# A change to a kernel

A Trainium2 kernel in Tile for eight cores. Each change is traced through the code before it is run; then its result is given, and at the end why.

## The inputs

From the reference program:

~~~python
kernel_name = 'mk_sandwich_d2_jaxref_r8_d471f6'
~~~

The reference program's inputs, by name, type and shape, before any split over the cores:

~~~text
L0_attn_x: bfloat16 [2, 1024, 128]
L0_attn_Wq: bfloat16 [128, 128]
L0_attn_Wk: bfloat16 [128, 128]
L0_attn_Wv: bfloat16 [128, 128]
L0_attn_Wproj: bfloat16 [128, 128]
L0_attn_bproj: bfloat16 [128]
L0_attn_Wpre: bfloat16 [128, 128]
L0_attn_bpre: bfloat16 [128]
L0_attn_pi: bfloat16 [1]
L0_ffn_router_weight: bfloat16 [8, 128]
L0_ffn_ff_pre_act_weight: bfloat16 [8, 512, 128]
L0_ffn_gate_weight: bfloat16 [8, 512, 128]
L0_ffn_ff_post_act_weight: bfloat16 [8, 128, 512]
L1_attn_Wq: bfloat16 [128, 128]
L1_attn_Wk: bfloat16 [32, 128]
L1_attn_Wv: bfloat16 [32, 128]
L1_attn_Wo: bfloat16 [128, 128]
L1_attn_E: bfloat16 [255, 8]
L1_ffn_fc1_A: bfloat16 [32, 128, 64]
L1_ffn_fc1_B: bfloat16 [32, 64, 512]
L1_ffn_fc2_A: bfloat16 [32, 512, 64]
L1_ffn_fc2_B: bfloat16 [32, 64, 128]
L1_ffn_fc1_logits: bfloat16 [32]
L1_ffn_fc2_logits: bfloat16 [32]
~~~

## The kernel

This version passes the check below. Parts that the changes do not touch are left out, as marked.

~~~python
import numpy as np
import ml_dtypes
from concourse import mybir
import concourse.bass as bass
AF = mybir.ActivationFunctionType
OP = mybir.AluOpType
AX = mybir.AxisListType
f32 = mybir.dt.float32
bf = mybir.dt.bfloat16
ALL = ("core_a", "core_b", "hbm")
GROUPS = [list(range(8))]
RS8 = float(1.0 / np.sqrt(8.0))
def input_shard_spec():
    return {
        "L0_attn_x": ("core_a", ("core_b", "hbm"), None),
        "L0_ffn_ff_pre_act_weight": (ALL, None, None),
        "L0_ffn_gate_weight": (ALL, None, None),
        "L0_ffn_ff_post_act_weight": (ALL, None, None),
        "L1_ffn_fc1_B": (None, None, ALL),
        "L1_ffn_fc2_A": (None, ALL, None),
    }
def _consts():
    p = np.arange(128)
    cb = np.zeros((128, 144), np.float32)
    cb[:, :128] = np.eye(128)
    cb[:, 128:144] = (p[:, None] // 8) == np.arange(16)[None]
    ce = np.zeros((128, 1024), np.float32)
    v = np.arange(512)
    j = 254 - np.clip(v - 128, 0, 254)
    for half in range(2):
        ce[:, 512 * half:512 * (half + 1)] = (p[:, None] + 128 * half) == j[None]
    pc = np.zeros((8, 128, 8), np.float32)
    for r in range(8):
        qb = r % 4
        pc[r, :, 0] = qb == 0
        pc[r, :, 1] = qb != 0
        pc[r, :, 2] = qb == 3
        pc[r, :, 3] = qb != 3
        pc[r, :, 4] = 256 * r + p
        for rr in range(1, 4):
            pc[r, :, 4 + rr] = qb + rr >= 4
    return cb.astype(ml_dtypes.bfloat16), ce.astype(ml_dtypes.bfloat16), pc
def kernel(tc, ins, outs):
    nc = tc.nc
# ... lines 45 to 48 left out
    pc_d = nc.inline_tensor(pcn, name="cst_core")
    idf_d = nc.inline_tensor(np.eye(128, dtype=np.float32), name="cst_idf")
    io_d = nc.inline_tensor(np.arange(512, dtype=np.float32)[None], name="cst_iota")
    pid = nc.partition_id()
    qb = pid % 4
    bat = pid // 4
    slots = [None] + [bat * 4 + (qb + rr) % 4 for rr in range(1, 4)]
    with tc.sbuf_pool(name="sb", bufs=1) as sb, tc.psum_pool(name="ps", bufs=1) as ps, \
            tc.tile_pool(name="dr", bufs=1, space=bass.MemoryType.DRAM) as dr:
        def mm(dt=f32):
            n = 512 if dt == f32 else 1024
            return ps.tile([128, n], dt, name="mm", tag="mm", bufs=3)
        def big(dt=f32):
            n = 1024 if dt == f32 else 2048
            return ps.tile([128, n], dt, name="S", tag="S", bufs=2)
        def ob():
            return ps.tile([128, 512], f32, name="O", tag="O", bufs=1)
        def tmp(shape, dt, name, bufs=2):
            return sb.tile(shape, dt, name=name, tag=name, bufs=bufs)
        def gather(dst, src):
            with tc.collective(replica_groups=GROUPS, shared_outs=[dst], sems=1) as cc:
                (recv,) = cc.sems
                inc = cc.remote_dma_broadcast_einops(dst, src, remote_sem=recv, repeat="R p f -> S p R f")
                cc.wait_inc(recv, inc, acquire=[dst])
        X = sb.tile([128, 2, 128], bf, name="X")
        x = ins["L0_attn_x"]
        nc.sync.dma_start(out=X[:], in_=x[0].rearrange("(n p) c -> p n c", p=128))
        cb = sb.tile([128, 144], bf, name="cb")
        nc.scalar.dma_start(out=cb[:], in_=cb_d[:, :])
        ident = cb[:, 0:128]
        msk = cb[:, 128:144]
        W0 = {}
        for k, e in (("Wq", nc.sync), ("Wk", nc.scalar), ("Wpre", nc.sync), ("Wv", nc.scalar)):
            W0[k] = sb.tile([128, 128], bf, name="W0" + k)
            e.dma_start(out=W0[k][:], in_=ins["L0_attn_" + k][:, :])
        bpre_r = sb.tile([1, 128], bf, name="bpre_r")
        nc.sync.dma_start(out=bpre_r[:], in_=ins["L0_attn_bpre"][:].unsqueeze(0))
        pib = sb.tile([128, 1], bf, name="pib")
        nc.sync.dma_start(out=pib[:], in_=ins["L0_attn_pi"][:].partition_broadcast(128))
        EW = sb.tile([128, 3, 4, 128], bf, name="EW")
        for i, k in enumerate(("ff_pre_act_weight", "gate_weight")):
            nc.sync.dma_start(out=EW[:, i], in_=ins["L0_ffn_" + k][0].rearrange("(n p) c -> p n c", p=128))
        nc.sync.dma_start(out=EW[:, 2], in_=ins["L0_ffn_ff_post_act_weight"][0].rearrange("h (n c) -> h n c", n=4))
        W0["Wproj"] = sb.tile([128, 128], bf, name="W0Wproj")
        nc.sync.dma_start(out=W0["Wproj"][:], in_=ins["L0_attn_Wproj"][:, :])
        rw_s = sb.tile([8, 128], bf, name="rw_s")
        nc.sync.dma_start(out=rw_s[:], in_=ins["L0_ffn_router_weight"][:, :])
        pc = sb.tile([128, 8], f32, name="pc")
        nc.sync.dma_start(out=pc[:], in_=pc_d[bass.ds(pid, 1)].rearrange("a p c -> p (a c)"))
        brow = sb.tile([128, 128], bf, name="brow")
        idf = sb.tile([128, 128], f32, name="idf")
        L1w = {k: sb.tile([rows, 128], bf, name="L1" + k) for k, rows in (("Wq", 128), ("Wk", 32), ("Wv", 32), ("Wo", 128))}
        Es = sb.tile([128, 2, 8], bf, name="Es")
        ce = sb.tile([128, 1024], bf, name="ce")
        A1 = sb.tile([128, 32, 64], bf, name="A1")
        B1 = sb.tile([128, 16, 64], bf, name="B1")
        A2 = sb.tile([64, 32, 64], bf, name="A2")
        B2 = sb.tile([128, 16, 128], bf, name="B2")
        lg = sb.tile([128, 2, 32], bf, name="lg")
        def touch(dsts, src):
            for d in dsts:
                nc.gpsimd.tensor_copy(d, src)
        def loads_b(src):
            touch([brow[0:1, 0:1], idf[0:1, 0:1], ce[0:1, 0:1]] + [L1w[k][0:1, 0:1] for k in L1w] + [lg[0:1, 0, 0:1], lg[0:1, 1, 0:1]], src)
            nc.sync.dma_start(out=brow[:], in_=ins["L0_attn_bproj"][:].partition_broadcast(128))
            nc.sync.dma_start(out=idf[:], in_=idf_d[:, :])
            for i in (1, 2):
                nc.sync.dma_start(out=lg[:, i - 1], in_=ins["L1_ffn_fc%d_logits" % i][:].partition_broadcast(128))
            for k in L1w:
                nc.sync.dma_start(out=L1w[k][:], in_=ins["L1_attn_" + k][:, :])
            nc.gpsimd.memset(Es[:], 0.0)
            nc.sync.dma_start(out=Es[:, 0], in_=ins["L1_attn_E"][0:128, :])
            nc.sync.dma_start(out=Es[0:127, 1], in_=ins["L1_attn_E"][128:255, :])
            nc.sync.dma_start(out=ce[:], in_=ce_d[:, :])
        def loads_c(src):
            touch([A1[0:1, 0, 0:1], B1[0:1, 0, 0:1], A2[0:1, 0, 0:1], B2[0:1, 0, 0:1]], src)
            nc.sync.dma_start(out=A1[:], in_=ins["L1_ffn_fc1_A"].rearrange("p i r -> i p r"))
            nc.sync.dma_start(out=B1[:], in_=ins["L1_ffn_fc1_B"].rearrange("(n a) r f -> (a r) n f", a=2))
            nc.sync.dma_start(out=A2[:], in_=ins["L1_ffn_fc2_A"].rearrange("p f r -> f p r"))
            nc.sync.dma_start(out=B2[:], in_=ins["L1_ffn_fc2_B"].rearrange("(n a) r f -> (a r) n f", a=2))
        nhalf = sb.tile([128, 2], f32, name="nhalf")
        nc.gpsimd.memset(nhalf[:], -0.5)
        warm = sb.tile([128, 512], bf, name="warm")
        nc.vector.memset(warm[:], 0.0)
        ones = sb.tile([1, 512], bf, name="ones")
        nc.gpsimd.memset(ones[:], 1.0)
        def rstd(var, n):
            ve = tmp([128, n], f32, "ve%d" % n, 3)
            nc.vector.tensor_scalar(ve[:], var, 1e-5, None, OP.add)
            rs = tmp([128, n], f32, "rs%d" % n, 3)
            nc.gpsimd.tensor_tensor(rs[:], ve[:], nhalf[:, 0:n], OP.pow)
            return rs
        def ln_stats(src):
            st = tmp([128, 6], f32, "st", 3)
            nc.vector.bn_stats(st[:], src)
            mv = tmp([128, 2], f32, "mv", 3)
            nc.vector.bn_aggr(mv[:], st[:])
            return mv[:, 0:1], rstd(mv[:, 1:2], 1)[:]
        def layernorm(dst, src):
            m, r = ln_stats(src)
            nc.vector.tensor_scalar(dst, src, m, r, OP.subtract, OP.mult)
        def ln_res_ln(y, res, x_new, x_ln):
            m, r = ln_stats(y)
            z = tmp([128, 128], f32, "z_res", 3)
            nc.vector.scalar_tensor_tensor(z[:], y, r, res, OP.mult, OP.add)
            layernorm(x_ln, z[:])
            mr = tmp([128, 1], f32, "mr", 3)
            nc.gpsimd.tensor_tensor(mr[:], m, r, OP.mult)
            nc.gpsimd.tensor_scalar(x_new, z[:], mr[:], None, OP.subtract)
        def adv(g, n=1):
            for _ in range(n):
                next(g, None)
        def drain(*gens):
            gens = list(gens)
            while gens:
                for g in list(gens):
                    try:
                        next(g)
                    except StopIteration:
                        gens.remove(g)
        def gseq(*gens):
            for g in gens:
                yield from g
        ET = mybir.EngineType
        ms = tc.manual_schedule(engines={ET.PE, ET.DVE, ET.Pool})
        ms.__enter__()
        def heat(dst, n):
            for _ in range(n):
                nc.tensor.matmul(dst, warm[:, 0:128], warm[:, 0:dst.shape[-1]], start=True, stop=True)
        wp = ob()
        heat(wp[:], 12)
        st = sb.tile([128, 2, 6], f32, name="st2")
        mv = sb.tile([128, 2, 2], f32, name="mv2")
        for t in range(2):
            nc.vector.bn_stats(st[:, t], X[:, t])
        for t in range(2):
            nc.vector.bn_aggr(mv[:, t], st[:, t])
        rs2 = rstd(mv[:, :, 1], 2)
        mskf = sb.tile([128, 16], f32, name="mskf")
        nc.vector.tensor_copy(mskf[:], msk)
        xn = sb.tile([128, 2, 128], bf, name="xn")
        for t in range(2):
            nc.vector.tensor_scalar(xn[:, t], X[:, t], mv[:, t, 0:1], rs2[:, t:t + 1], OP.subtract, OP.mult)
        xnT = sb.tile([128, 4, 256], bf, name="xnT")
        p = mm(bf)
        for t in range(2):
# ... lines 195 to 197 left out
        xnA = sb.tile([128, 8, 256], bf, name="xnA")
        gather(xnA[:], xnT[:, 0])
        Va = sb.tile([128, 8, 16, 9], bf, name="Va0")
        nc.gpsimd.memset(Va[:, 0:2], 1.0)
        nc.gpsimd.memset(Va[:, 2:8], 1.0)
        pis = sb.tile([128, 1], f32, name="pis")
        kT = sb.tile([128, 4, 256], bf, name="kT0")
        preT = sb.tile([128, 4, 256], bf, name="preT")
        EL = sb.tile([128, 8, 256], bf, name="EL")
        qz = sb.tile([128, 16, 256], bf, name="qz0")
        qT = sb.tile([128, 256], bf, name="qT0")
        preqs = sb.tile([128, 256], bf, name="preqs")
        xno = sb.tile([128, 2, 128], f32, name="xno")
        resid = sb.tile([128, 2, 128], f32, name="resid")
        def qzb(quad, qt):
            for h in range(4 * quad, 4 * quad + 4):
                nc.vector.tensor_scalar(qz[:, h, qt * 128:(qt + 1) * 128], qT[:, qt * 128:(qt + 1) * 128], mskf[:, h:h + 1], None, OP.mult)
        def pre_mm(p, r):
            nc.tensor.matmul(p, bpre_r[:], ones[:, 0:256], start=True, stop=False)
            nc.tensor.matmul(p, W0["Wpre"][:], xnT[:, r], start=False, stop=True)
        def pre_act(p):
            th = tmp([128, 256], f32, "th", 2)
            nc.scalar.activation(th[:], p, AF.Tanh, scale=0.5)
            return th
        def pre_dve(p, th, r):
            nc.vector.scalar_tensor_tensor(preT[:, r], th[:], 1.0, p, OP.add, OP.mult)
        def v_mm(p, r):
            for t in range(2):
                nc.tensor.matmul(p[:, t * 128:(t + 1) * 128], xnT[:, r, t * 128:t * 128 + 128], W0["Wv"][:], start=True, stop=True)
        def v_dve(p, r):
            nc.vector.tensor_copy(Va[:, 2 * r:2 * r + 2, :, 0:8].rearrange("p n h d -> p (n h) d"), p[:, 0:256].rearrange("p (n d) -> p n d", d=8))
        def el_mm(p, r):
            for t in range(2):
                nc.tensor.matmul(p[:, t * 256:(t + 1) * 256], preT[:, r, t * 128:(t + 1) * 128], preT[:, 0], start=True, stop=True)
        def el_act(p, r):
            nc.scalar.activation(EL[:, 2 * r:2 * r + 2], p[:].rearrange("p (n q) -> p n q", n=2), AF.Exp, scale=pis[:])
        def rgen(r):
            p = mm()
            nc.tensor.matmul(p[:, 0:256], W0["Wk"][:], xnT[:, r], start=True, stop=True)
            pre_mm(p[:, 256:512], r)
            yield
            nc.vector.tensor_copy(kT[:, r], p[:, 0:256])
            th = pre_act(p[:, 256:512])
            yield
            pre_dve(p[:, 256:512], th, r)
            yield
            pv = mm()
            v_mm(pv, r)
            yield
            v_dve(pv, r)
            pe = mm()
            el_mm(pe, r)
            yield
            el_act(pe, r)
            yield
        pa = mm()
# ... lines 254 to 261 left out
        WTo = sb.tile([128, 3, 4, 128], bf, name="WTo")
        gmp = {}
        def gm_t(i):
            gmp[i] = mm(bf)
            for c in range(4):
                nc.tensor.transpose(gmp[i][:, c * 128:(c + 1) * 128], EW[:, i, c], ident)
        def gm_e(i, act):
            src = gmp[i][:, 0:512].rearrange("p (n c) -> p n c", n=4)
            if act:
                nc.scalar.copy(WTo[:, i], src)
            else:
                nc.vector.tensor_copy(WTo[:, i], src)
        gm_t(0)
        gm_e(0, True)
        qzb(0, 0)
        WA = sb.tile([128, 8, 1536], bf, name="WA")
        rwT = sb.tile([128, 8], f32, name="rwT")
        def g_router_w():
            p = mm(bf)
            nc.tensor.transpose(p[:, 0:8], rw_s[:], ident[0:8, 0:8])
            yield
            nc.vector.tensor_copy(rwT[:], p[:, 0:8])
        W1 = sb.tile([128, 4, 128], bf, name="W1")
        W2 = sb.tile([128, 4, 128], bf, name="W2")
        wse = []
        def g_l1ffn_lg():
            for i in range(2):
                mx = sb.tile([128, 1], f32, name="lmx%d" % i)
                nc.vector.reduce_max(mx[:], lg[:, i], AX.X)
                nmx = sb.tile([128, 1], f32, name="lnm%d" % i)
                nc.gpsimd.tensor_scalar(nmx[:], mx[:], -1.0, None, OP.mult)
                yield
                ex = sb.tile([128, 32], f32, name="lex%d" % i)
                sm = sb.tile([128, 1], f32, name="lsm%d" % i)
                nc.scalar.activation(ex[:], lg[:, i], AF.Exp, bias=nmx[:], accum_out=sm[:])
                yield
                rc = sb.tile([128, 1], f32, name="lrc%d" % i)
                nc.vector.reciprocal(rc[:], sm[:])
                w = sb.tile([128, 16], f32, name="lw%d" % i)
                e2 = ex[:].rearrange("p (n a) -> p n a", a=2)
                for a in range(2):
                    s = slice(64 * a, 64 * a + 64)
                    nc.gpsimd.tensor_scalar(w[s, :], e2[s, :, a], rc[s, :], None, OP.mult)
                wse.append(w)
                yield
        W12 = sb.tile([128, 8, 128], bf, name="W12")
        A1T = sb.tile([128, 16, 128], bf, name="A1T")
        A2T = sb.tile([128, 16, 64], bf, name="A2T")
        def g_l1ffn_w():
# ... lines 311 to 331 left out
            W12o = sb.tile([128, 128], bf, name="W12o")
# ... lines 333 to 346 left out
        def g_l1ffn_w2():
            nc.gpsimd.tensor_copy(W1[:].rearrange("p j (a f) -> p (j a) f", a=2), W12[:, :, 0:64])
            W2t = sb.tile([128, 4, 128], bf, name="W2t")
            nc.gpsimd.tensor_copy(W2t[:].rearrange("p j (a f) -> p (j a) f", a=2), W12[:, :, 64:128])
            yield
            yield
            yield
            p = mm(bf)
            for j in range(4):
                nc.tensor.transpose(p[:, j * 128:(j + 1) * 128], W2t[:, j], ident)
            yield
            nc.vector.tensor_copy(W2[:], p[:, 0:512].rearrange("p (n c) -> p n c", n=4))
        WT1 = {"Wk": sb.tile([128, 4, 32], bf, name="L1Tk"), "Wqp": sb.tile([128, 4, 4, 8], bf, name="L1Tqp"),
               "Wqr": sb.tile([128, 16, 16, 8], bf, name="L1Tqr"), "Wv": sb.tile([128, 32], bf, name="L1Tv"),
               "Wo": sb.tile([128, 128], bf, name="L1To")}
        T = sb.tile([128, 496], bf, name="T")
        Tm = sb.tile([128, 240], bf, name="Tm")
        Tp = sb.tile([128, 240], bf, name="Tp")
        efar = sb.tile([128, 4], f32, name="efar")
        def g_l1attn_T():
            p = mm()
            for half in range(2):
                nc.tensor.matmul(p[0:8, :], Es[:, half], ce[:, 512 * half:512 * (half + 1)], start=half == 0, stop=half == 1)
            yield
            exs = sb.tile([8, 512], bf, name="exs")
            nc.vector.tensor_copy(exs[:], p[0:8, :])
            exd = dr.tile([8, 512], bf, name="exd")
            nc.sync.dma_start(out=exd[:], in_=exs[:])
            for i in range(16):
                nc.sync.dma_start(out=T[8 * i:8 * i + 8, :], in_=exd[:, 15 - i:15 - i + 496])
        def g_l1attn_E():
            ef = sb.tile([128, 4], f32, name="ef")
            nc.gpsimd.tensor_copy(ef[:, 0:1], T[:, 495:496])
            nc.gpsimd.tensor_copy(ef[:, 1:2], T[:, 0:1])
            t0 = sb.tile([128, 2], f32, name="t0")
# ... lines 382 to 385 left out
            df = sb.tile([128, 1], f32, name="df")
# ... lines 387 to 389 left out
        def g_l1attn_w():
            for k, n in (("Wq", 128), ("Wk", 32), ("Wv", 32), ("Wo", 128)):
# ... lines 392 to 394 left out
                if k == "Wk":
                    nc.vector.tensor_copy(WT1[k][:], p[:, 0:32].unsqueeze(1).to_broadcast([128, 4, 32]))
                elif k == "Wq":
                    t = sb.tile([128, 128], bf, name="L1Tq")
# ... lines 399 to 401 left out
                    for a in range(4):
                        nc.gpsimd.tensor_copy(WT1["Wqr"][:, 4 * a:4 * a + 4], t2[:, a].unsqueeze(2).to_broadcast([128, 4, 16, 8]))
                else:
                    nc.vector.tensor_copy(WT1[k][:], p[:, 0:n])
                yield
        def qk_mm(q):
            S = ps.tile([128, 2, 4, 128], f32, name="S", tag="S", bufs=2)
            qt, quad = q["qt"], q["quad"]
            for u, kt in enumerate(q["pr"]):
                nb = q["near"](qt, kt) if q["near"] else None
                nc.tensor.matmul(S[:, u], q["lhs"](qt, kt), q["qz"][:, 4 * quad:4 * quad + 4, qt * 128:(qt + 1) * 128],
                                 start=True, stop=True)
                if nb is not None:
                    nb(S[:, u], quad)
                if q.get("sub") is not None:
                    nc.tensor.matmul(S[:, u], neg16[:], q["sub"][:, 4 * quad:4 * quad + 4], start=False, stop=True, skip_group_check=True)
                if q["EL"] == "pe":
                    nc.tensor.matmul(S[:, u], preT[:, kt // 2, (kt % 2) * 128:(kt % 2) * 128 + 128],
                                     preqs[:, qt * 128:(qt + 1) * 128].unsqueeze(1).to_broadcast([128, 4, 128]),
                                     start=False, stop=True, skip_group_check=True)
            return S
        def run_steps(steps, fa={}, fm={}, fb={}, late=0):
            n = len(steps)
            Ss, Ps, due = {}, {}, {}
            Oc = {}
            def qk(i):
                Ss[i] = qk_mm(steps[i])
            def av(i):
                q = steps[i]
                qt, quad = q["qt"], q["quad"]
                if q["first"]:
                    if qt in q["before"]:
                        q["before"][qt](Oc.get(qt - 1))
                    Oc[qt] = ob()[:, 0:144].rearrange("p (h d) -> p h d", d=9)
                P = Ps.pop(i)
                for u, kt in enumerate(q["pr"]):
                    for hq in range(4):
                        h = 4 * quad + hq
                        nc.tensor.matmul(Oc[qt][:, h], P[:, u, hq], q["v"](kt, h), start=q["first"] and u == 0 and hq == 0,
                                         stop=q["last"] and u == 1 and hq == 3, skip_group_check=True)
            nq = [0]
            Pq = {}
            def mul(i):
                q = steps[i]
                P = Pq.pop(i)
                P2 = tmp([128, 2, 4, 128], bf, "P2", 5)
                e = q["EL"][:, q["pr"][0]:q["pr"][0] + 2, q["qt"] * 128:(q["qt"] + 1) * 128]
                (nc.gpsimd if q["pool"] else nc.vector).tensor_tensor(P2[:], P[:], e.unsqueeze(2).to_broadcast([128, 2, 4, 128]), OP.mult)
                Ps[i] = P2
                due.setdefault(i + (4 if q["pool"] else 2), []).append(i)
            def upto(k):
                while nq[0] <= min(k, n - 1):
                    qk(nq[0])
                    nq[0] += 1
            upto(0 if late else 1)
            for i in range(n):
                for f in fa.get(i, ()):
                    f()
                q = steps[i]
                P = tmp([128, 2, 4, 128], bf, "P", 5)
                nc.scalar.activation(P[:], Ss.pop(i)[:], AF.Exp)
                for f in fm.get(i, ()):
                    f()
                upto(i + 1 if i < late else i + 2)
                if q["EL"] is not None and q["EL"] != "pe":
                    Pq[i] = P
                else:
                    Ps[i] = P
                    due.setdefault(i + 1, []).append(i)
                if i - 1 in Pq:
                    mul(i - 1)
                for j in sorted(due.pop(i, ())):
                    av(j)
                for f in fb.get(i, ()):
                    f()
            for k in sorted(Pq):
                mul(k)
            for k in sorted(due):
                for j in sorted(due[k]):
                    av(j)
            return Oc
        x1 = sb.tile([128, 2, 128], f32, name="x1")
        x1lT = sb.tile([128, 2, 128], bf, name="x1lT")
        gw = sb.tile([128, 2, 8], f32, name="gw")
        lrt = sb.tile([128, 2, 8], f32, name="lrt")
        t8t = sb.tile([128, 2, 8], f32, name="t8t")
        selt = sb.tile([128, 2, 8], f32, name="selt")
        okt = sb.tile([128, 2, 16], f32, name="okt")
        F = sb.tile([128, 16], bf, name="F")
        nc.gpsimd.memset(F[:], 0.0)
        onec = sb.tile([128, 1], bf, name="onec")
        nc.gpsimd.memset(onec[:], 1.0)
        neg16 = sb.tile([16, 128], bf, name="neg16")
        nc.gpsimd.memset(neg16[:], -1.0)
        flag = sb.tile([1, 1], mybir.dt.int32, name="flag")
        def l0_norm(O, qt=None):
            on = tmp([128, 16, 8], bf, "on")
            rec = tmp([128, 16], f32, "rec")
            nc.vector.reciprocal(rec[:], O[:, :, 8])
            if qt is not None:
                hi = tmp([128, 16], f32, "rechi")
                nc.gpsimd.tensor_scalar(okt[:, qt], rec[:], 1e-30, None, OP.is_ge)
                nc.gpsimd.tensor_scalar(hi[:], rec[:], 1e8, None, OP.is_le)
                nc.gpsimd.tensor_tensor(okt[:, qt], okt[:, qt], hi[:], OP.mult)
            nc.vector.tensor_tensor(on[:], O[:, :, 0:8], rec[:].unsqueeze(2).to_broadcast([128, 16, 8]), OP.mult)
            return on
        def g_ln_res_ln(y, res, x_new, x_ln):
# ... lines 509 to 526 left out
        def g_l0_post(qt, on):
# ... lines 528 to 558 left out
            nb = tmp([128, 1], f32, "nb")
            nc.vector.tensor_scalar(nb[:], t8[:, 0:1], t8[:, 1:2], -0.5, OP.add, OP.mult)
            t = tmp([128, 8], f32, "tr")
            nc.scalar.activation(t[:], l, AF.Tanh, bias=nb[:])
            yield
            z = tmp([128, 8], f32, "z")
# ... lines 565 to 568 left out
        acc = sb.tile([128, 2, 128], f32, name="acc")
        def g_expert(qt, e):
# ... lines 571 to 573 left out
            else:
                P = big()
# ... lines 576 to 592 left out
            if e == 0:
                nc.scalar.activation(acc[:, qt], po, AF.Copy, scale=g)
            else:
                t = tmp([128, 128], f32, "tacc", 3)
                nc.scalar.activation(t[:], po, AF.Copy, scale=g)
                nc.gpsimd.tensor_tensor(acc[:, qt], acc[:, qt], t[:], OP.add)
        def g_pipe(gens, lag):
# ... lines 600 to 602 left out
            while gens or live:
                if gens and k % lag == 0:
                    live.append(gens.pop(0))
                for g in list(live):
                    try:
                        next(g)
                    except StopIteration:
                        live.remove(g)
                k += 1
                yield
        ons = {}
        def mkstep0(i):
            qt, j = i // 16, i % 16
            pr, quad = j // 4, j % 4
            return dict(qt=qt, quad=quad, pr=(2 * pr, 2 * pr + 1), near=None, qz=qz, EL="pe" if j in (3, 11) else EL,
                        lhs=lambda q_, kt: kT[:, kt // 2, (kt % 2) * 128:(kt % 2) * 128 + 128],
                        v=lambda kt, h: Va[:, kt, h], first=j == 0, last=j == 15,
                        before={1: lambda O: ons.__setitem__(0, l0_norm(O, 0))},
                        pool=i in (6, 9))
        def f_start():
            nc.vector.tensor_scalar(pis[:], pib[:], float(0.25 / np.sqrt(128.0)), None, OP.mult)
            pre_dve(pb_[:, 0:256], th0, 0)
            pe = mm()
            el_mm(pe, 0)
            el_act(pe, 0)
            qzb(1, 0)
            nc.vector.tensor_scalar(preqs[:], preT[:, 0], pis[:], None, OP.mult)
            v_dve(pb_[:, 256:512], 0)
        rg = {r: rgen(r) for r in range(1, 4)}
        gT = g_l1attn_T()
        gE = g_l1attn_E()
        post0 = None
        def A(g, n=1):
            return lambda: adv(g, n)
        def f_resid():
            for t in range(2):
                nc.gpsimd.tensor_scalar(xno[:, t], X[:, t], mv[:, t, 0:1], rs2[:, t:t + 1], OP.subtract, OP.mult)
            nc.gpsimd.tensor_tensor(resid[:], xno[:], brow[:].unsqueeze(1).to_broadcast([128, 2, 128]), OP.add)
        hold = {}
        def f_post0():
            hold["p0"] = g_l0_post(0, ons[0])
        def P0(n):
            return lambda: adv(hold["p0"], n)
        c0 = gseq(rg[1], rg[2], rg[3], gT, g_router_w(), g_l1attn_w())
        from collections import defaultdict
        fa, fm, fb = defaultdict(list), defaultdict(list), defaultdict(list)
        fm[0] = [f_start]
        fm[1] = [lambda: qzb(2, 0)]
        fm[2] = [lambda: qzb(3, 0)]
        def f_copies():
            for r in range(1, 4):
                nc.vector.tensor_copy(xnT[:, r:r + 1], xnA[:, bass.ds(slots[r], 1)])
        fm[1].append(f_copies)
        for where, sl in ((fa, (3, 4, 6, 7, 9, 10)), (fb, (2, 3, 4, 5, 6, 7, 8, 9, 10)), (fm, (5, 8, 11))):
            for i in sl:
                where[i].append(A(c0))
        fb[0].append(lambda: gm_t(1))
        fb[1].append(lambda: (gm_e(1, False), gm_t(2)))
        fb[2].append(lambda: (gm_e(2, False), gather(WA[:], WTo[:].rearrange("p a n c -> p (a n c)"))))
        fb[5].append(lambda: loads_b(xnT[0:1, 1, 0:1]))
        fb[11].append(f_resid)
        fb[12].append(lambda: loads_c(WA[0:1, 0, 0:1]))
        for qd in range(4):
            fb[11 + qd].append(lambda qd=qd: qzb(qd, 1))
        for i in range(12, 18):
            fa[i].append(A(c0))
            fb[i].append(A(c0))
        fb[18].append(lambda: (adv(c0, 20), f_post0()))
        for i in range(19, 31):
            fa[i].append(P0(1))
        gfl = g_l1ffn_lg()
        for i in range(19, 25):
            fb[i].append(A(gfl))
        fb[25].append(A(gE))
        exp0 = g_pipe([g_expert(0, e) for e in range(8)], 1)
        fb[31].append(lambda: (drain(hold["p0"]), adv(exp0)))
        Oc = run_steps([mkstep0(i) for i in range(32)], fa, fm, fb, late=3)
        on1 = l0_norm(Oc[1], 1)
        gf = g_l1ffn_w()
        post1 = g_l0_post(1, on1)
        for k in range(40):
            done = next(post1, "x") == "x"
            if next(exp0, "x") == "x":
                adv(gf)
                if done:
                    break
        x2 = sb.tile([128, 2, 128], f32, name="x2")
        x2l = sb.tile([128, 2, 128], bf, name="x2l")
        x2T = sb.tile([128, 2, 128], bf, name="x2T")
        KVr = sb.tile([128, 4, 328], bf, name="KVr")
        KV = KVr[:, 0]
        nc.gpsimd.memset(KV[:, 256:328], 1.0)
        qz1 = sb.tile([128, 16, 256], bf, name="qz1")
        qT1 = sb.tile([128, 256], bf, name="qT1")
        Qbd = sb.tile([128, 16, 256], bf, name="Qbd")
        def g_l1_in(qt):
            yield from g_ln_res_ln(acc[:, qt], x1[:, qt], x2[:, qt], x2l[:, qt])
            yield
            p = mm(bf)
            nc.tensor.transpose(p[:, 0:128], x2l[:, qt], ident)
            yield
            nc.vector.tensor_copy(x2T[:, qt], p[:, 0:128])
            yield
            p = mm()
            nc.tensor.matmul(p[:, 0:128], WT1["Wk"][:].rearrange("p a n -> p (a n)"), x2T[:, qt], start=True, stop=True)
            nc.tensor.matmul(p[:, 128:160], x2T[:, qt], WT1["Wv"][:], start=True, stop=True)
            yield
            nc.vector.tensor_copy(KV[:, qt * 128:qt * 128 + 128], p[:, 0:128])
            nc.vector.tensor_copy(KV[:, 256 + 36 * qt:292 + 36 * qt].rearrange("p (n d) -> p n d", d=9)[:, :, 0:8], p[:, 128:160].rearrange("p (n d) -> p n d", d=8))
        def g_l1_qz(qt, alloc):
            sl = slice(qt * 128, qt * 128 + 128)
            p = alloc()
            nc.tensor.matmul(p[:, 0:128], WT1["Wqp"][:].rearrange("p a g d -> p (a g d)"), x2T[:, qt], start=True, stop=True)
            yield
            nc.vector.tensor_copy(qT1[:, sl], p[:, 0:128])
            for quad in range(4):
                for h in range(4 * quad, 4 * quad + 4):
                    nc.vector.tensor_scalar(qz1[:, h, sl], qT1[:, sl], mskf[:, h:h + 1], None, OP.mult)
                yield
        def g_l1_qbd(qt, alloc):
            sl = slice(qt * 128, qt * 128 + 128)
            for quad in range(4):
                p = alloc()
                for j in range(4):
                    nc.tensor.matmul(p[:, j * 128:(j + 1) * 128], WT1["Wqr"][:, 4 * quad + j].rearrange("p i d -> p (i d)"), x2T[:, qt], start=True, stop=True)
                yield
                nc.vector.tensor_tensor(Qbd[:, 4 * quad:4 * quad + 4, sl].rearrange("p h (g i) -> p h g i", i=16),
                                        p[:, 0:512].rearrange("p (h g i) -> p h g i", h=4, i=16),
                                        msk.unsqueeze(1).unsqueeze(1).to_broadcast([128, 4, 8, 16]), OP.mult)
        drain(g_pipe([g_expert(1, e) for e in range(8)], 1), gseq(g_l1_in(0), g_l1_qz(0, mm)))
        nc.scalar.activation(tmp([128, 1], f32, "dume")[:], nhalf[:, 0:1], AF.Exp)
        lb0 = g_l1_qbd(0, mm)
        for _ in g_l1_in(1):
            adv(gf, 2)
        drain(gf)
        adv(lb0, 2)
        KVa = sb.tile([128, 8, 328], bf, name="KVa")
        gather(KVa[:], KV)
        nearset = {0: {7: -1, 0: 0, 1: 1}, 1: {0: 0, 1: 1, 2: 2}}
        def near1(qt, kt):
            if kt not in nearset[qt]:
                return None
            r = nearset[qt][kt]
            def emit(Sk, quad):
                for gl in range(8):
                    gq = 8 * qt + gl
                    off = 128 * r - 16 * gq
                    if r == -1:
                        w = Tm[:, off + 240:off + 368]
                    elif r == 2:
                        w = Tp[:, off - 16:off + 112]
                    else:
                        w = T[:, off + 240:off + 368]
                    nc.tensor.matmul(Sk[:, :, gl * 16:(gl + 1) * 16], w, Qbd[:, 4 * quad:4 * quad + 4, gq * 16:(gq + 1) * 16],
                                     start=False, stop=True, skip_group_check=True)
            return emit
        kfar = sb.tile([128, 4, 256], bf, name="kfar")
        def lhs1(qt, kt):
            src = KVr if kt in nearset[qt] else kfar
            return src[:, kt // 2, (kt % 2) * 128:(kt % 2) * 128 + 128]
        def l1_norm(O):
            on = tmp([128, 4, 4, 8], bf, "on1")
            rec = tmp([128, 16], f32, "rec")
            nc.vector.reciprocal(rec[:], O[:, :, 8])
            nc.vector.tensor_tensor(on[:].rearrange("p g a d -> p a g d"), O[:, :, 0:8].rearrange("p (a g) d -> p a g d", a=4),
                                    rec[:].rearrange("p (a g) -> p a g", a=4).unsqueeze(3).to_broadcast([128, 4, 4, 8]), OP.mult)
            return on
        x3 = sb.tile([128, 2, 128], f32, name="x3")
        x3T = sb.tile([128, 2, 128], bf, name="x3T")
        def g_l1_post(qt, on, alloc):
            p = alloc(bf)
            nc.tensor.transpose(p[:, 0:128], on[:].rearrange("p g a d -> p (g a d)"), ident)
            yield
            onT = tmp([128, 128], bf, "onT")
            nc.vector.tensor_copy(onT[:], p[:, 0:128])
            yield
            p = alloc()
            nc.tensor.matmul(p[:, 0:128], onT[:], WT1["Wo"][:], start=True, stop=True)
            yield
            y = tmp([128, 128], f32, "y")
            nc.vector.tensor_copy(y[:], p[:, 0:128])
            xl = tmp([128, 128], bf, "xl3")
            yield from g_ln_res_ln(y[:], x2[:, qt], x3[:, qt], xl[:])
            yield
            p = alloc(bf)
            nc.tensor.transpose(p[:, 0:128], xl[:], ident)
            yield
            nc.vector.tensor_copy(x3T[:, qt], p[:, 0:128])
        seq = [[(0, q) for q in range(4)] + [(r, q) for q in range(4) for r in (1, 3, 2)],
               [(r, q) for q in range(4) for r in (0, 2, 1, 3)]]
        def mkstep1(i):
            qt, j = i // 16, i % 16
            pr, quad = seq[qt][j]
            return dict(qt=qt, quad=quad, pr=(2 * pr, 2 * pr + 1), near=near1, qz=qz1, EL=None, lhs=lhs1,
                        v=lambda kt, h: KVr[:, kt // 2, 256 + 36 * (kt % 2) + 9 * (h % 4):256 + 36 * (kt % 2) + 9 * (h % 4) + 9],
                        first=j == 0, last=j == 15, before={1: lambda O: ons.__setitem__(2, l1_norm(O))}, pool=False)
        def f_remote(rr):
            nc.vector.tensor_copy(KVr[:, rr:rr + 1], KVa[:, bass.ds(slots[rr], 1)])
            nc.vector.tensor_scalar(kfar[:, rr], KVr[:, rr, 0:256], efar[:, rr:rr + 1], None, OP.add)
        def g_flags():
            sq = sb.tile([128, 256], bf, name="sq")
            nc.gpsimd.tensor_tensor(sq[:], preT[:, 0], preT[:, 0], OP.mult)
            nc.vector.reduce_max(F[:, 9:10], qT1[:], AX.X, apply_absolute_value=True)
            yield
            p = mm()
            for t in range(2):
                nc.tensor.matmul(p[:, t:t + 1], sq[:, t * 128:(t + 1) * 128], onec[:], start=True, stop=True)
            nc.vector.reduce_max(F[:, 10:11], KV[:, 0:256], AX.X, apply_absolute_value=True)
            yield
            nc.vector.tensor_copy(F[:, 12:14], p[:, 0:2])
            nc.vector.reduce_max(F[:, 11:12], Es[:].rearrange("p a d -> p (a d)"), AX.X, apply_absolute_value=True)
            s1 = sb.tile([128, 1], f32, name="okS")
            nc.vector.reduce_sum(s1[:], okt[:].rearrange("p a b -> p (a b)"), AX.X)
            nc.gpsimd.tensor_scalar(F[:, 8:9], s1[:], -1.0, 32.0, OP.mult, OP.add)
            nc.gpsimd.tensor_tensor(F[:, 0:8], selt[:, 0], selt[:, 1], OP.add)
            FA = sb.tile([128, 8, 16], bf, name="FA")
# ... lines 819 to 827 left out
            rc_ = sb.tile([128, 1], f32, name="rcm")
            nc.vector.reduce_max(rc_[:], pt[:, 0:128], AX.X)
            fs = sb.tile([1, 16], f32, name="fs")
            nc.vector.reduce_sum(fs[:], p[0:1, 0:128].rearrange("p (r c) -> p c r", c=16), AX.X)
            yield
            p = mm()
            nc.tensor.transpose(p[0:1, 0:128], rc_[:], idf[:])
            yield
            r3 = sb.tile([1, 16], f32, name="r3")
            nc.vector.reduce_max(r3[:], p[0:1, 0:128].rearrange("p (r c) -> p c r", c=16), AX.X)
            g = nc.gpsimd
            n1 = sb.tile([1, 4], f32, name="n1")
# ... lines 840 to 850 left out
            ft = sb.tile([1, 1], f32, name="ft")
            nc.vector.reduce_sum(ft[:], fs[:, 0:10], AX.X)
            nc.vector.tensor_copy(flag[:], ft[:])
        lq1 = gseq(g_l1_qz(1, mm), g_l1_qbd(1, mm))
        def f_post2():
            hold["p2"] = g_l1_post(0, ons[2], mm)
        fa = {3: [lambda: f_remote(1), lambda: f_remote(3), lambda: f_remote(2)]}
        fm = {0: [A(lb0)], 1: [A(lb0)], 2: [A(lb0)]}
        fb = {}
        for i in range(4, 14):
            fb.setdefault(i, []).append(A(lq1))
        gw2 = gseq(g_l1ffn_w2(), g_flags())
        for i in range(14, 18):
            fb.setdefault(i, []).append(A(gw2, 2))
        fb.setdefault(18, []).append(f_post2)
        for i in range(18, 31):
            fb.setdefault(i, []).append(A(gw2))
        for i in range(19, 32):
            fb.setdefault(i, []).append(lambda: adv(hold["p2"]))
        Oc = run_steps([mkstep1(i) for i in range(32)], fa, fm, fb, late=3)
        on1 = l1_norm(Oc[1])
        drain(gw2)
        drain(hold["p2"])
        xo = sb.tile([128, 2, 128], bf, name="xo")
        ov = out.rearrange("b t c -> (b t) c").rearrange("(r n p) c -> n p r c", p=128, n=2)
        def g_ffn(qt):
# ... lines 877 to 894 left out
            gather(xall[:], xo[:, qt])
            (nc.sync if qt == 0 else nc.scalar).dma_start(out=ov[qt], in_=xall[:])
        def g_tail():
            yield from g_l1_post(1, on1, big)
            yield
            yield from g_ffn(1)
        drain(g_tail(), g_ffn(0))
        ms.__exit__(None, None, None)
        def guarded(step, n_steps, norm):
            res = {}
            for qt in range(2):
                steps = [dict(step(16 * qt + j), pool=False) for j in range(16)]
                for q in steps:
                    if q["EL"] is not None:
                        q["EL"] = "pe"
                M8 = tmp([128, 8, 16], f32, "M8", 1)
                for q in steps:
                    S = qk_mm(q)
                    Sb = tmp([128, 2, 4, 128], bf, "P", 5)
                    nc.scalar.copy(Sb[:], S[:])
                    p = mm(bf)
                    for u in range(2):
                        for hq in range(4):
                            c = 4 * u + hq
                            nc.tensor.transpose(p[:, c * 128:(c + 1) * 128], Sb[:, u, hq], ident)
                    nc.vector.reduce_max(M8[:, q["pr"][0]:q["pr"][0] + 2, 4 * q["quad"]:4 * q["quad"] + 4],
                                         p[:].rearrange("p (u h k) -> p u h k", u=2, h=4), AX.X)
                M = tmp([128, 16], bf, "Mb", 1)
                nc.vector.reduce_max(M[:], M8[:].rearrange("p k h -> p h k"), AX.X)
                p = mm(bf)
                nc.tensor.transpose(p[0:16, 0:128], M[:], ident)
                mT = tmp([16, 128], bf, "mT", 1)
                nc.vector.tensor_copy(mT[:], p[0:16, 0:128])
                Mbd = tmp([16, 16, 128], bf, "Mbd", 1)
                nc.vector.tensor_tensor(Mbd[:], mT[:].unsqueeze(1).to_broadcast([16, 16, 128]),
                                        ident[0:16, 0:16].unsqueeze(2).to_broadcast([16, 16, 128]), OP.mult)
                for j, q in enumerate(steps):
                    q["sub"] = Mbd
                    q["before"] = {}
                res[qt] = norm(run_steps(steps)[qt])
            return res
        def capacity():
            ex = tmp([128, 8], f32, "cex", 1)
            ss = tmp([128, 4], f32, "css", 1)
            w = sb.tile([128, 2, 8], f32, name="capw")
            v = sb.tile([128, 2, 8], f32, name="capv")
            for qt in range(2):
                nc.vector.tensor_scalar(ss[:, 0:1], t8t[:, qt, 0:1], -1.0, None, OP.mult)
                nc.scalar.activation(ex[:], lrt[:, qt], AF.Exp, bias=ss[:, 0:1])
                nc.vector.tensor_tensor(ex[:], ex[:], selt[:, qt], OP.mult)
                nc.vector.reduce_sum(ss[:, 1:2], ex[:], AX.X)
                nc.vector.reciprocal(ss[:, 2:3], ss[:, 1:2])
                nc.vector.tensor_scalar(w[:, qt], ex[:], ss[:, 2:3], None, OP.mult)
# ... lines 948 to 951 left out
            vT = sb.tile([16, 128], f32, name="vT")
            nc.vector.tensor_copy(vT[:], p[0:16, 0:128])
            vA = sb.tile([16, 8, 128], f32, name="vA")
            gather(vA[:], vT[:])
            vd = dr.tile([8, 8, 2, 128], f32, name="vd")
            for n in range(2):
                nc.sync.dma_start(out=vd[:, :, n, :], in_=vA[8 * n:8 * n + 8])
            io = sb.tile([128, 512], f32, name="io")
            nc.sync.dma_start(out=io[:], in_=io_d[0, :].partition_broadcast(128))
            own = sb.tile([128, 2, 4], f32, name="own")
            c1 = sb.tile([128, 512], f32, name="c1")
            c2 = sb.tile([128, 512], f32, name="c2")
            lt = sb.tile([128, 512], f32, name="lt")
            rk = sb.tile([128, 2, 8], f32, name="rk")
            rt = sb.tile([128, 1], f32, name="rt")
# ... lines 967 to 969 left out
            for e in range(8):
                for ch in range(4):
                    B = tmp([128, 512], f32, "capB", 2)
# ... lines 973 to 1014 left out
~~~

## The check

Each version is built for the chip and then run in the instruction-level simulator with its race detector on. The run must end, and the outputs must be finite and agree with the reference within bounds. A version can fail by a data race, a semaphore race, a deadlock, NaN or inf, wrong values, a read of memory that it has not written, or a refusal by the build. The simulator fills memory that was never written with NaN and refuses most reads of bytes that still belong to an earlier tile. Tile gives a tile its slot at its first write; tiles of one tag take their slots in the order in which the code first writes them, while other ready work may be reordered; a deadlock over slots is found when the kernel is built.

## Change 1, to the kernel above

~~~diff
--- before.py
+++ after.py
@@ -21,9 +21,10 @@
     }
 def _consts():
     p = np.arange(128)
-    cb = np.zeros((128, 144), np.float32)
+    cb = np.zeros((128, 148), np.float32)
     cb[:, :128] = np.eye(128)
     cb[:, 128:144] = (p[:, None] // 8) == np.arange(16)[None]
+    cb[:, 144:148] = (p[:, None] // 8) % 4 == np.arange(4)[None]
     ce = np.zeros((128, 1024), np.float32)
     v = np.arange(512)
     j = 254 - np.clip(v - 128, 0, 254)
@@ -73,10 +74,11 @@
         X = sb.tile([128, 2, 128], bf, name="X")
         x = ins["L0_attn_x"]
         nc.sync.dma_start(out=X[:], in_=x[0].rearrange("(n p) c -> p n c", p=128))
-        cb = sb.tile([128, 144], bf, name="cb")
+        cb = sb.tile([128, 148], bf, name="cb")
         nc.scalar.dma_start(out=cb[:], in_=cb_d[:, :])
         ident = cb[:, 0:128]
         msk = cb[:, 128:144]
+        msk4 = cb[:, 144:148]
         W0 = {}
         for k, e in (("Wq", nc.sync), ("Wk", nc.scalar), ("Wpre", nc.sync), ("Wv", nc.scalar)):
             W0[k] = sb.tile([128, 128], bf, name="W0" + k)
@@ -184,8 +186,8 @@
         for t in range(2):
             nc.vector.bn_aggr(mv[:, t], st[:, t])
         rs2 = rstd(mv[:, :, 1], 2)
-        mskf = sb.tile([128, 16], f32, name="mskf")
-        nc.vector.tensor_copy(mskf[:], msk)
+        mskf = sb.tile([128, 4], f32, name="mskf")
+        nc.vector.tensor_copy(mskf[:], msk4)
         xn = sb.tile([128, 2, 128], bf, name="xn")
         for t in range(2):
             nc.vector.tensor_scalar(xn[:, t], X[:, t], mv[:, t, 0:1], rs2[:, t:t + 1], OP.subtract, OP.mult)
@@ -204,13 +206,13 @@
         kT = sb.tile([128, 4, 256], bf, name="kT0")
         preT = sb.tile([128, 4, 256], bf, name="preT")
         EL = sb.tile([128, 8, 256], bf, name="EL")
-        qz = sb.tile([128, 16, 256], bf, name="qz0")
+        qz = sb.tile([128, 4, 256], bf, name="qz0")
         qT = sb.tile([128, 256], bf, name="qT0")
         preqs = sb.tile([128, 256], bf, name="preqs")
         xno = sb.tile([128, 2, 128], f32, name="xno")
         resid = sb.tile([128, 2, 128], f32, name="resid")
-        def qzb(quad, qt):
-            for h in range(4 * quad, 4 * quad + 4):
+        def qzb(qt):
+            for h in range(4):
                 nc.vector.tensor_scalar(qz[:, h, qt * 128:(qt + 1) * 128], qT[:, qt * 128:(qt + 1) * 128], mskf[:, h:h + 1], None, OP.mult)
         def pre_mm(p, r):
             nc.tensor.matmul(p, bpre_r[:], ones[:, 0:256], start=True, stop=False)
@@ -273,7 +275,7 @@
                 nc.vector.tensor_copy(WTo[:, i], src)
         gm_t(0)
         gm_e(0, True)
-        qzb(0, 0)
+        qzb(0)
         WA = sb.tile([128, 8, 1536], bf, name="WA")
         rwT = sb.tile([128, 8], f32, name="rwT")
         def g_router_w():
@@ -406,11 +408,13 @@
                 yield
         def qk_mm(q):
             S = ps.tile([128, 2, 4, 128], f32, name="S", tag="S", bufs=2)
-            qt, quad = q["qt"], q["quad"]
-            for u, kt in enumerate(q["pr"]):
-                nb = q["near"](qt, kt) if q["near"] else None
-                nc.tensor.matmul(S[:, u], q["lhs"](qt, kt), q["qz"][:, 4 * quad:4 * quad + 4, qt * 128:(qt + 1) * 128],
+            qt, kt = q["qt"], q["kt"]
+            nb = q["near"](qt, kt) if q["near"] else None
+            for u, quad in enumerate(q["quads"]):
+                rows = slice(32 * quad, 32 * quad + 32)
+                nc.tensor.matmul(S[:, u], q["lhs"](qt, kt)[rows], q["qz"][rows, :, qt * 128:(qt + 1) * 128],
                                  start=True, stop=True)
+            for u, quad in enumerate(q["quads"]):
                 if nb is not None:
                     nb(S[:, u], quad)
                 if q.get("sub") is not None:
@@ -428,13 +432,13 @@
                 Ss[i] = qk_mm(steps[i])
             def av(i):
                 q = steps[i]
-                qt, quad = q["qt"], q["quad"]
+                qt, kt = q["qt"], q["kt"]
                 if q["first"]:
                     if qt in q["before"]:
                         q["before"][qt](Oc.get(qt - 1))
                     Oc[qt] = ob()[:, 0:144].rearrange("p (h d) -> p h d", d=9)
                 P = Ps.pop(i)
-                for u, kt in enumerate(q["pr"]):
+                for u, quad in enumerate(q["quads"]):
                     for hq in range(4):
                         h = 4 * quad + hq
                         nc.tensor.matmul(Oc[qt][:, h], P[:, u, hq], q["v"](kt, h), start=q["first"] and u == 0 and hq == 0,
@@ -445,8 +449,8 @@
                 q = steps[i]
                 P = Pq.pop(i)
                 P2 = tmp([128, 2, 4, 128], bf, "P2", 5)
-                e = q["EL"][:, q["pr"][0]:q["pr"][0] + 2, q["qt"] * 128:(q["qt"] + 1) * 128]
-                (nc.gpsimd if q["pool"] else nc.vector).tensor_tensor(P2[:], P[:], e.unsqueeze(2).to_broadcast([128, 2, 4, 128]), OP.mult)
+                e = q["EL"][:, q["kt"], q["qt"] * 128:(q["qt"] + 1) * 128]
+                (nc.gpsimd if q["pool"] else nc.vector).tensor_tensor(P2[:].rearrange("p u h q -> p (u h) q"), P[:].rearrange("p u h q -> p (u h) q"), e.unsqueeze(1).to_broadcast([128, 8, 128]), OP.mult)
                 Ps[i] = P2
                 due.setdefault(i + (4 if q["pool"] else 2), []).append(i)
             def upto(k):
@@ -613,8 +617,8 @@
         ons = {}
         def mkstep0(i):
             qt, j = i // 16, i % 16
-            pr, quad = j // 4, j % 4
-            return dict(qt=qt, quad=quad, pr=(2 * pr, 2 * pr + 1), near=None, qz=qz, EL="pe" if j in (3, 11) else EL,
+            kt, half = j // 2, j % 2
+            return dict(qt=qt, kt=kt, quads=(2 * half, 2 * half + 1), near=None, qz=qz, EL="pe" if j in (3, 11) else EL,
                         lhs=lambda q_, kt: kT[:, kt // 2, (kt % 2) * 128:(kt % 2) * 128 + 128],
                         v=lambda kt, h: Va[:, kt, h], first=j == 0, last=j == 15,
                         before={1: lambda O: ons.__setitem__(0, l0_norm(O, 0))},
@@ -625,7 +629,6 @@
             pe = mm()
             el_mm(pe, 0)
             el_act(pe, 0)
-            qzb(1, 0)
             nc.vector.tensor_scalar(preqs[:], preT[:, 0], pis[:], None, OP.mult)
             v_dve(pb_[:, 256:512], 0)
         rg = {r: rgen(r) for r in range(1, 4)}
@@ -647,8 +650,6 @@
         from collections import defaultdict
         fa, fm, fb = defaultdict(list), defaultdict(list), defaultdict(list)
         fm[0] = [f_start]
-        fm[1] = [lambda: qzb(2, 0)]
-        fm[2] = [lambda: qzb(3, 0)]
         def f_copies():
             for r in range(1, 4):
                 nc.vector.tensor_copy(xnT[:, r:r + 1], xnA[:, bass.ds(slots[r], 1)])
@@ -662,8 +663,7 @@
         fb[5].append(lambda: loads_b(xnT[0:1, 1, 0:1]))
         fb[11].append(f_resid)
         fb[12].append(lambda: loads_c(WA[0:1, 0, 0:1]))
-        for qd in range(4):
-            fb[11 + qd].append(lambda qd=qd: qzb(qd, 1))
+        fb[12].append(lambda: qzb(1))
         for i in range(12, 18):
             fa[i].append(A(c0))
             fb[i].append(A(c0))
@@ -692,7 +692,7 @@
         KVr = sb.tile([128, 4, 328], bf, name="KVr")
         KV = KVr[:, 0]
         nc.gpsimd.memset(KV[:, 256:328], 1.0)
-        qz1 = sb.tile([128, 16, 256], bf, name="qz1")
+        qz1 = sb.tile([128, 4, 256], bf, name="qz1")
         qT1 = sb.tile([128, 256], bf, name="qT1")
         Qbd = sb.tile([128, 16, 256], bf, name="Qbd")
         def g_l1_in(qt):
@@ -715,8 +715,8 @@
             nc.tensor.matmul(p[:, 0:128], WT1["Wqp"][:].rearrange("p a g d -> p (a g d)"), x2T[:, qt], start=True, stop=True)
             yield
             nc.vector.tensor_copy(qT1[:, sl], p[:, 0:128])
-            for quad in range(4):
-                for h in range(4 * quad, 4 * quad + 4):
+            for half in range(2):
+                for h in range(2 * half, 2 * half + 2):
                     nc.vector.tensor_scalar(qz1[:, h, sl], qT1[:, sl], mskf[:, h:h + 1], None, OP.mult)
                 yield
         def g_l1_qbd(qt, alloc):
@@ -788,12 +788,12 @@
             nc.tensor.transpose(p[:, 0:128], xl[:], ident)
             yield
             nc.vector.tensor_copy(x3T[:, qt], p[:, 0:128])
-        seq = [[(0, q) for q in range(4)] + [(r, q) for q in range(4) for r in (1, 3, 2)],
-               [(r, q) for q in range(4) for r in (0, 2, 1, 3)]]
+        seq = [[(k, f) for k in (0, 1) for f in range(2)] + [(k, f) for k in (2, 7, 3, 6, 4, 5) for f in range(2)],
+               [(k, f) for k in (0, 3, 1, 4, 2, 5, 6, 7) for f in range(2)]]
         def mkstep1(i):
             qt, j = i // 16, i % 16
-            pr, quad = seq[qt][j]
-            return dict(qt=qt, quad=quad, pr=(2 * pr, 2 * pr + 1), near=near1, qz=qz1, EL=None, lhs=lhs1,
+            kt, half = seq[qt][j]
+            return dict(qt=qt, kt=kt, quads=(2 * half, 2 * half + 1), near=near1, qz=qz1, EL=None, lhs=lhs1,
                         v=lambda kt, h: KVr[:, kt // 2, 256 + 36 * (kt % 2) + 9 * (h % 4):256 + 36 * (kt % 2) + 9 * (h % 4) + 9],
                         first=j == 0, last=j == 15, before={1: lambda O: ons.__setitem__(2, l1_norm(O))}, pool=False)
         def f_remote(rr):
@@ -917,8 +917,8 @@
                         for hq in range(4):
                             c = 4 * u + hq
                             nc.tensor.transpose(p[:, c * 128:(c + 1) * 128], Sb[:, u, hq], ident)
-                    nc.vector.reduce_max(M8[:, q["pr"][0]:q["pr"][0] + 2, 4 * q["quad"]:4 * q["quad"] + 4],
-                                         p[:].rearrange("p (u h k) -> p u h k", u=2, h=4), AX.X)
+                    h0 = 4 * q["quads"][0]
+                    nc.vector.reduce_max(M8[:, q["kt"], h0:h0 + 8], p[:].rearrange("p (h k) -> p h k", h=8), AX.X)
                 M = tmp([128, 16], bf, "Mb", 1)
                 nc.vector.reduce_max(M[:], M8[:].rearrange("p k h -> p h k"), AX.X)
                 p = mm(bf)
~~~

### Trace

1. The diff, hunk by hunk.
- `_consts`: `cb` grows to 148 columns; columns 144:148 hold `(p//8) % 4 == arange(4)`.
- `cb` tile: 148 wide, with new view `msk4`.
- `mskf`: `[128, 4]`, copied from `msk4`.
- `qz`: `[128, 4, 256]`; `qzb(qt)` writes four head slots.
- `qzb(0)` replaces `qzb(0, 0)`.
- `qk_mm`: one `kt`, two quads, 32-row operands; the extras move to a second loop. PSUM tag `S`.
- `av`, `mul`: indices follow `kt` and `quads`; the `EL` broadcast changes.
- `mkstep0`, `f_start`, `fm[1]`, `fm[2]`, `fb[11..14]`: new step order; the `qzb` calls collapse into `fb[12]`.
- `qz1`: `[128, 4, 256]`; `g_l1_qz` writes in two halves.
- `seq`, `mkstep1`: layer 1 steps become (kt, half).
- `guarded`: the `M8` slice changes.

2. Mask arithmetic. Layer 0 head h owns partitions 8h to 8h+7, so quad a owns partitions 32a to 32a+31. For p=40, (40//8)%4 = 1, which is head slot 1 of quad 1, that is head 5, and 40 = 8·5. Taking rows 32a..32a+31 of `qz` with slot hq therefore gives head 4a+hq. The contraction that was over 128 rows with zeros elsewhere is now over the 32 non-zero rows. In layer 1 the projection is `p (a g d)` and `Wk` is broadcast four times over `a`, so rows 32a hold the same k block; the sums match there too. `mskf` values 0 and 1 are exact in bf16.

3. Are the 32-row matmuls legal? Both `lhs(...)[rows]` and `qz[rows, ...]` start at 0, 32, 64 or 96, the row tile starts that the Trainium skill's TensorE page allows, and both operands share the start. The output has 128 partitions and 4·128 = 512 fp32, exactly one bank.

4. Do the two row tiles collide in PSUM? The Trainium skill's PSUM page says that TensorE writes from different row tiles may not meet in one bank and quadrant. `S` is `[128, 2, 4, 128]` f32, 4096 bytes a partition, two banks; u=0 takes the first and u=1 the second. The pair is thus in separate banks. The next use of that slot is two steps later and follows the `AF.Exp` read of it. The later `preT` and near matmuls are full 128-row ones, which occupy every row group.

5. In `guarded`, `neg16[:]` has 16 rows at partition 0, and with half=1 it follows a quad 2 matmul (rows 64..95) into the same bank, with only the quad 3 matmul between. For layer 0, or a far layer 1 `kt`, this is a possible row tile overlap. The code that decides whether `guarded` executes is left out, so this remains a risk and not a finding.

6. Accumulation start. For j=0, `start=` is true only at u=0, hq=0, head 0, which clears the `O` bank's bits. Heads 1..7 then overwrite, heads 8..15 overwrite at j=1, and later steps add. `due` gives step 0 at i=2 and step 1 at i=3, so step 0 is first. With pool steps 6 and 9, step 6 lands at i=10 and step 9 at i=13, both inside qt=0. The last is j=15 at i=17, before step 16's first `av` at 18.

7. Layer 0 data readiness. Earlier `r` was j//4; now kt=j//2 and kt//2 is j//4 again, so the `rgen` schedule meets the same block at the same step. `preqs` is written in `fm[0]`; the first "pe" step, 3, is emitted at i=2 by `upto(3)`. `qzb(1)` is in `fb[12]`; step 16 is emitted by `upto(16)` at i=14. Both hold. `qT`'s writer is among left-out lines.

8. `mul`: `e` is `[128,128]`, unsqueezed to `[128, 8, 128]`; `P` and `P2` merge `u h` to 8. Shapes agree and all operands are in SBUF. In `guarded`, `h0:h0+8` receives eight maxima for one `kt`, with u, hq in head order. Coverage of `M8` is 8 kts × 16 heads.

9. `seq[0]` lists kts 0,1,2,7,3,6,4,5, each with two halves: 16 steps. `seq[1]` covers 0,3,1,4,2,5,6,7: 16 steps. Remote blocks (kt ≥ 2) are filled at `fa[3]`; step 4 (kt=2) is emitted at i=3 by `upto(5)`, after `fa[3]`. That order closes the question.

10. `lq1` for qt=1: `g_l1_qz` now has 3 yields and `g_l1_qbd` 4, against 10 advances at `fb[4..13]`. Seven yields plus the final stretch need 8 advances, so `Qbd` for qt=1 is complete before step 16 is emitted at i=14.

11. Is `Qbd` for qt=0 complete in time for step 0? `near1` reads `Qbd[:, 4 * quad:4 * quad + 4, gq * 16:(gq + 1) * 16]` for the quad passed. The writer is `lb0 = g_l1_qbd(0, mm)`, which for each quad does four matmuls, yields, then writes `Qbd` for that quad. `adv(lb0, 2)`: the first advance runs the quad 0 matmuls and yields; the second writes `Qbd` quad 0, runs the quad 1 matmuls and yields. So only quad 0 is written. The remainder comes from `fm = {0: [A(lb0)], 1: [A(lb0)], 2: [A(lb0)]}`: quad 1 at i=0, quad 2 at i=1, quad 3 at i=2.

12. Old order: step 0 used (0, quad 0), emitted by `upto(0)`; step 1 (quad 1) came after `fm[0]`; step 2 (quad 2) after `fm[1]`; step 3 (quad 3) after `fm[2]`. Each quad was written just before its reader.

13. New order: `seq[0][0]` is (0, 0), so `quads=(0, 1)`. `upto(0 if late else 1)` with late=3 emits `qk(0)` before the loop. kt=0 is in `nearset[0]` with r=0, so `nb(S[:, 0], 0)` reads quad 0, written, and `nb(S[:, 1], 1)` reads `Qbd[:, 4:8, 0:128]`, not yet written. Step 1 (quads 2, 3) is emitted at i=0 after `fm[0]`, when quads 0 and 1 alone exist; it reads two more unwritten quads.

14. Could something else write them? `Qbd` is a single tile with one slot, written only by `g_l1_qbd`; no memset of it is printed, and the gather between concerns `KVa`. Under `manual_schedule` PE keeps code order, and a read cannot depend on a write traced after it; the later write only waits for that read. So the first near matmul for quad 1 reads bytes with no earlier writer, on every schedule. NaN in S would follow from it.

15. Weighing. The masks, banks, step coverage and layer 0 order hold. The `guarded` row tile question is only possible. The forecast is a failure by a read of never-written memory.

Verdict before the run: it reads memory that it has not written, or goes out of bounds (chance of passing: 4 in 100).

### Result

The version read memory that it had not written, or went out of bounds.

~~~text
concourse.bass_interp.WorkerFailure: Worker process crashed during simulation: 1 (exit code 1), 2 (exit code 1), 3 (exit code 1), 4 (exit code 1), 5 (exit code 1), 6 (exit code 1), 7 (exit code 1), 8 (exit code 1)
Worker 1 raised RuntimeError: Attempt to read data for sbuf tensor Qbd_1235 (id: 233) accessed memory that's uninitialized
(The other workers' errors are in this exception's `raised`, and on stderr.)
~~~

## Trying a fix

Step 13 found the fault; steps 11 and 14 support it. Worker 1's tensor Qbd_1235 (id: 233) is the `Qbd` of layer 1, read before its writes. With the new step order kept, a repair must supply quad 1 before `qk(0)` and quads 2 and 3 before `qk(1)`: here three advances of `lb0`, then two in `fm[0]`.

~~~diff
--- before.py
+++ after.py
@@ -736,5 +736,5 @@
             adv(gf, 2)
         drain(gf)
-        adv(lb0, 2)
+        adv(lb0, 3)
         KVa = sb.tile([128, 8, 328], bf, name="KVa")
         gather(KVa[:], KV)
@@ -856,5 +856,5 @@
             hold["p2"] = g_l1_post(0, ons[2], mm)
         fa = {3: [lambda: f_remote(1), lambda: f_remote(3), lambda: f_remote(2)]}
-        fm = {0: [A(lb0)], 1: [A(lb0)], 2: [A(lb0)]}
+        fm = {0: [A(lb0, 2)]}
         fb = {}
         for i in range(4, 14):
~~~

The third advance writes quad 1 before step 0; the two in `fm[0]` write quads 2 and 3 before `upto(1)` emits step 1. The total of five advances is unchanged. For qt=1, eight of ten advances suffice. The remaining risks are wrong values hidden so far, and in `guarded` the 16-row `neg16` matmul after a matmul of another row tile. A pass is likely. Chance of passing: 84 in 100.

The patched version passed the check.

The run confirms the recount: three advances before step 0 and two in `fm[0]` give every near read of `Qbd` an earlier writer. It does not prove either hunk alone, and the patched version was not run on a chip. The patch cures the fault and keeps the new step order. It gives up the spreading of the last quads' work over `fm[1]` and `fm[2]`. No other printed place shows the slip.

## Why change 1 failed

The rule comes from the message and the code: a read traced before its write gets no wait for it. Before the change, one quad per step let one advance between steps suffice. On a chip (not run), the near matmuls would add products of whatever bytes lay there to the scores.

The trace in hindsight. The forecast was right. Steps 11 to 13 decided it; their counts hold. Step 1 is false in "the `qzb` calls collapse into `fb[12]`": only the four qt=1 calls of `fb[11..14]` do; those in `f_start`, `fm[1]` and `fm[2]` were qt=0 and fall into `qzb(0)`. Step 7 leaves `qT`'s writer to left-out lines, and step 5 the code that calls `guarded`. Step 5's row tile doubt stays open: the patched version has the same `qk_mm` lines, and its simulator pass settles nothing for a chip. The result confirms step 14's missing writer; the simulator refused the read, so step 14's NaN was not observed.

To carry over. When a change makes one step use several pieces that a generator writes one per advance, recount the advances made before each step is emitted, the step emitted ahead of the loop first.
